# A change to a kernel

A Trainium2 kernel in raw Bass. Each change is traced through the code before it is run; then its result is given, and at the end why.

## The inputs

From the reference program:

~~~python
kernel_name = 'mk_decoder_postln_d1_seqx_r8_646e5b'
~~~

The reference program's inputs, by name, type and shape:

~~~text
x: float32 [32, 64, 128]
ctx_1024: float32 [32, 64, 128]
L0_attn_w_qkv: float32 [128, 384]
L0_attn_b_qkv: float32 [384]
L0_attn_w_out: float32 [128, 128]
L0_attn_b_out: float32 [128]
L0_xattn_Wq: float32 [128, 128]
L0_xattn_Wk: float32 [128, 128]
L0_xattn_Wv: float32 [128, 128]
L0_ffn_clip_x: float32 [1]
L0_ffn_clip_down: float32 [1]
L0_ffn_w_gate: float32 [352, 128]
L0_ffn_w_up: float32 [352, 128]
L0_ffn_w_down: float32 [128, 352]
~~~

## The kernel

This version passes the check below. Parts that the changes do not touch are left out, as marked.

~~~python
from contextlib import ExitStack
import concourse.bass as bass
from concourse import mybir
F32 = mybir.dt.float32
BF16 = mybir.dt.bfloat16
ALU = mybir.AluOpType
ACT = mybir.ActivationFunctionType
AX = mybir.AxisListType
P = 128
B, T, C = 32, 64, 128
H, HD = 16, 8
PAIRS = B // 2
GROUPS = 4
GP = PAIRS // GROUPS
GT = 2 * GP * T
STAGES = 2 * GROUPS
TILES = B * T // P
I_FF = 352
CHUNKS = [128, 128, 96]
SCALE = float(HD) ** -0.5
QMAX = 127.0
ROUND = 1.5 * 2.0 ** 23
EPS = 1e-5
TERMS = 6
PIECES = 3
ROWS = TERMS * 2 * HD
MROWS = 2 * PIECES
KW, QW = GT * 2, GT
SMAX = 8
MAX_AFTER = [(0, 1), (2, 3), (4, 5), (6, 7)] + [()] * 4
def is_self(G):
    return G < GROUPS
# ... lines 33 to 55 left out
NORMS = [4] * (2 * GROUPS - 1) + [2] * 2 + [4] * 4
NORM_X2 = GROUPS
NORM_OUT = 2 * GROUPS + 1
def misc_units():
    order = []
    order.extend([("k", 0), ("q", 0), ("v", 0), ("bias", 0), ("k", 1), ("q", 1), ("max", 0), ("k", 2), ("q", 2), ("v", 1)])
    for G in range(STAGES):
        for i in range(9):
            order.extend(name for name, at in side_work(G) if at == i)
    order.extend([("x2Ta", 0), ("x2Tb", 0), ("xmaxT", 0), ("xmaxB", 0)])
    return {name: n for n, name in enumerate(order)}
def decoder_layer(nc, xT, ctxT, x_lane, w_qkv, b_qk, b_v, w_out, b_out, w_cross, clip_x, clip_down,
                  w_gate, w_up, w_down, ident, causal, ones_rows, out):
    unit = misc_units()
    with ExitStack() as ctx:
        def sb(name, shape, dt=F32):
            return ctx.enter_context(nc.sbuf_tensor(name, shape, dt))
        def ps(name, shape):
            return ctx.enter_context(nc.psum_tensor(name, shape, F32))
        def sem(name):
            return ctx.enter_context(nc.semaphore(name))
        k_dram = nc.dram_tensor("k_pieces", (STAGES, PIECES, 2, P, KW // 2), BF16, kind="Internal").ap()
        q_dram = nc.dram_tensor("q_pieces", (STAGES, PIECES, 2, P, QW // 2), BF16, kind="Internal").ap()
        m_dram = nc.dram_tensor("max_pieces", (STAGES, 2, PIECES, 32, P), BF16, kind="Internal").ap()
        XT = sb("XT", [P, GROUPS, GT])
        CT = sb("CT", [P, GROUPS, GT])
        X1T = sb("X1T", [P, GROUPS, GT])
        X0 = sb("X0", [P, 2, PAIRS // 2, C])
        X1 = sb("X1", [P, 2, PAIRS // 2, C])
        X2 = sb("X2", [P, 2, PAIRS // 2, C])
        X2T = XT[:].rearrange("p g x -> p (g x)")
# ... lines 87 to 89 left out
        KP = sb("k_cut", [P, PIECES, KW], BF16)
        QP = sb("q_cut", [P, PIECES, QW], BF16)
        qf, kf = sb("q_full", [P, GT]), sb("k_full", [P, GT])
        mx = sb("neg_max", [P, 64])
        MP = sb("max_split", [64, PIECES, P], BF16)
        m_rest = sb("max_rest", [64, P])
        PT = [sb(f"probs{i}", [P, GT]) for i in range(4)]
        OT = sb("att_lanes", [P, 2, 16, 32])
        rsum = sb("sum_inverse", [P, 2, 16, 2])
        ON = sb("att_norm", [P, 4, C])
        AT = sb("att_T", [P, GT])
        stats, mv = sb("stats", [P, 4, 6]), sb("mean_var", [P, 2, 4, 2])
        rstd, shift, minus_half = sb("rstd", [P, 2, 4]), sb("minus_mean_rstd", [P, 2, 4]), sb("minus_half", [P, 4])
        var_eps, neg_mean = sb("var_eps", [P, 2, 4]), sb("neg_mean", [P, 2, 4])
        Wqkv, Wout, Wx = sb("Wqkv", [P, 3 * C]), sb("Wout", [P, C]), sb("Wx", [P, 3 * C])
# ... lines 105 to 110 left out
        WGU, WD = sb("w_gate_up", [P, 6, C]), sb("w_down", [P, I_FF])
# ... lines 112 to 115 left out
        ones = sb("ones", [P, P])
        xmax, gmax = sb("x_absmax", [P, GROUPS + 1]), sb("abs_max", [P, 4])
        hmax = sb("h_absmax", [P, 12])
        qscale = sb("q_scale", [P, 4])
        gu_scale = sb("gu_scale", [P, 6])
        magic, spare = sb("magic", [P, 1]), sb("spare", [P, 1])
        Xq = sb("Xq", [P, TILES * P], BF16)
        act_silu = PT[0:2]
        h_all = kst[0][:].bitcast(F32).rearrange("p (t x) -> p t x", x=GT)
        h_more = kst[1][:].bitcast(F32).rearrange("p (t x) -> p t x", x=GT)
        hq = kst[2][:].rearrange("p (t x) -> p t x", x=GT)
        h_round = [qst[i][:].bitcast(F32) for i in range(2)]
        def h_of(n):
            return h_all[:, n, :] if n < 8 else h_more[:, n - 8, :]
        SM = [ps(f"scores_max{i}", [P, 512]) for i in range(2)]
        SE = [ps(f"scores_exp{i}", [P, 512]) for i in range(2)]
        OP = [ps(f"att{i}", [P, 512]) for i in range(2)]
        MI = [ps(f"misc{i}", [P, 512]) for i in range(2)]
        xt_in = [sem(f"xt_in{g}") for g in range(GROUPS)]
        ct_in = [sem(f"ct_in{g}") for g in range(GROUPS)]
        w_in, ident_in, x0_in, wx_in, bias_in, ffn_in = (
            sem(n) for n in ("w_in", "ident_in", "x0_in", "wx_in", "bias_in", "ffn_in"))
        ones_in = sem("ones_in")
        consts_set = sem("consts_set")
# ... lines 140 to 146 left out
        smax_ready, smax_free = sem("smax_ready"), sem("smax_free")
        sexp_ready, exp_done, pv_done = sem("sexp_ready"), sem("exp_done"), sem("pv_done")
        att_free = sem("att_free")
        k_split, q_split = sem("k_split"), sem("q_split")
        k_stored, q_stored = sem("k_stored"), sem("q_stored")
        stack_in = [sem(f"stack_in{i}") for i in range(3)]
        mp_ready, mp_stored = sem("mp_ready"), sem("mp_stored")
        max_in = [sem(f"max_in{i}") for i in range(3)]
        on_ready = sem("on_ready")
        var_ready = sem("var_ready")
        rstd_ready = sem("rstd_ready")
        pool_step = sem("pool_step")
        normed = sem("normed")
        y_scaled, out_sum = sem("y_scaled"), sem("out_sum")
        wq_ready = sem("wq_ready")
        sig_exp = sem("sig_exp")
        gmax_ready = sem("gmax_ready")
        qscale_ready = sem("qscale_ready")
        round_done, xq_ready = sem("round_done"), sem("xq_ready")
        gate_ready, silu_done, h_done = sem("gate_ready"), sem("silu_done"), sem("h_done")
        hround_done, hq_ready = sem("hround_done"), sem("hq_ready")
        down_ready = sem("down_ready")
        stored = sem("stored")
        dve_step = sem("dve_step")
        block = ctx.enter_context(nc.Block())
        def group_tiles(x, g, us=(0, 1)):
            return [x[:, b, 2 * g + u, :] for b in range(2) for u in us]
        def norm_tiles(n):
            if n < NORM_X2:
                return group_tiles(X1, n)
            if n < NORM_X2 + GROUPS - 1:
                return group_tiles(X2, n - NORM_X2)
            if n < NORM_OUT:
                return group_tiles(X2, GROUPS - 1, (n - NORM_OUT + 2,))
            flat = X1[:].rearrange("p b u c -> p (b u) c")
            return [flat[:, 4 * (n - NORM_OUT) + i, :] for i in range(4)]
        def wait_read(engine, name):
            engine.wait_ge(misc_free[unit[name] % 2], unit[name] // 2 + 1)
        def pairs(x):
            return x[:].rearrange("p (n b t) -> p n b t", b=2, n=GP)
        def by_half(t):
            return QP[:, t, :].rearrange("p (b n t) -> p n b t", b=2, n=GP)
        def diagonal(t):
            base = KP[:, t, :]
            return bass.AP(base.tensor, base.offset, [list(base.ap[0]), [P, GP], [GP * P + T, 2], [1, T]])
        def copy_x2t(read, name, g, u0, u1):
            m = read(name)
            cols = X2T.rearrange("c (b u x) -> c b u x", b=2, x=P)[:, :, 2 * g + u0:2 * g + u1, :]
            mm = nc.scalar.activation(cols, m[:, 0:2 * P * (u1 - u0)].rearrange("c (b u x) -> c b u x", b=2, x=P), ACT.Copy)
            mm.then_inc(misc_free[unit[name] % 2], 1)
        @block.sync
        def _(sp):
# ... lines 199 to 203 left out
            def load_ones(i):
                sp.dma_start(kst[i][ROWS:P, :].rearrange("r (n x) -> r n x", x=4 * P),
                             ones_rows.bitcast(BF16).rearrange("r (n x) -> r n x", n=1).to_broadcast((P - ROWS, GP * H // 4, 4 * P))
                             ).then_inc(ones_in, 16)
            load_ones(0)
            sp.dma_start(XT[:, 1], xT[:, 1]).then_inc(xt_in[1], 16)
            def store_k(G):
                sp.wait_ge(k_split, G + 1)
                sp.dma_start(k_dram[G].rearrange("t b p x -> p (t b) x"),
                             KP[:].rearrange("p t (b x) -> p (t b) x", b=2)).then_inc(k_stored, 16)
            def store_q(G):
                sp.wait_ge(q_split, G + 1)
                sp.dma_start(q_dram[G].rearrange("t b p x -> p (t b) x"),
                             QP[:].rearrange("p t (b x) -> p (t b) x", b=2)).then_inc(q_stored, 16)
            def load_k(G):
                sp.wait_ge(k_stored, 16 * (G + 1))
                if G >= 3:
                    sp.wait_ge(sexp_ready, 8 * (G - 2))
                kd = k_dram[G].rearrange("t b (d h) x -> (t b d) (h x)", h=H)
                row = 0
                for pieces in (3, 2, 1):
                    n = pieces * 2 * HD
                    sp.dma_start(kst[G % 3][row:row + n, :], kd[0:n]).then_inc(stack_in[G % 3], 16)
                    row += n
            def load_q(G):
                sp.wait_ge(q_stored, 16 * (G + 1))
                qd = q_dram[G].rearrange("t b (d h) x -> (t b d) (h x)", h=H)
                for r, piece in enumerate((0, 0, 0, 1, 1, 2)):
                    sp.dma_start(qst[G % 3][16 * r:16 * r + 16, :],
                                 qd[16 * piece:16 * piece + 16]).then_inc(stack_in[G % 3], 16)
            def move_max(G):
                sp.wait_ge(mp_ready, G + 1)
                for b in range(2):
                    sp.dma_start(m_dram[G, b].rearrange("t r x -> r t x"),
                                 MP[32 * b:32 * b + 32]).then_inc(mp_stored, 16)
                sp.wait_ge(mp_stored, 32 * (G + 1))
                sp.dma_start(qst[G % 3][ROWS:ROWS + MROWS, :],
                             m_dram[G].rearrange("b t r x -> (b t) (r x)")).then_inc(max_in[G % 3], 16)
            for G in range(2):
                store_k(G)
                store_q(G)
                load_k(G)
                load_q(G)
                sp.dma_start(XT[:, G + 2], xT[:, G + 2]).then_inc(xt_in[G + 2], 16)
                load_ones(G + 1)
            move_max(0)
            store_k(2)
            for G in range(STAGES):
                if 1 <= G < GROUPS:
                    sp.dma_start(CT[:, G], ctxT[:, G]).then_inc(ct_in[G], 16)
                if G == 1:
                    for src, slots, last in ((w_gate, 0, 4), (w_up, 2, 5)):
                        sp.dma_start(WGU[:, slots:slots + 2, :],
                                     src[0:256].rearrange("(n p) c -> p n c", p=P)).then_inc(ffn_in, 16)
                        sp.dma_start(WGU[0:96, last, :], src[256:I_FF]).then_inc(ffn_in, 16)
                    sp.dma_start(WD[:], w_down).then_inc(ffn_in, 16)
                    sp.dma_start(clips[:, 0:1], clip_x.partition_broadcast(P)).then_inc(ffn_in, 16)
                    sp.dma_start(clips[:, 1:2], clip_down.partition_broadcast(P)).then_inc(ffn_in, 16)
                if G + 2 < STAGES:
                    load_k(G + 2)
                    store_q(G + 2)
                    load_q(G + 2)
                if G + 1 < STAGES:
                    move_max(G + 1)
                if G == 0:
                    sp.dma_start(X0[:].rearrange("p b u c -> p (b u) c"), x_lane).then_inc(x0_in, 16)
                    sp.dma_start(CT[:, 0], ctxT[:, 0]).then_inc(ct_in[0], 16)
                if G + 3 < STAGES:
                    store_k(G + 3)
            for n in range(4):
                sp.wait_ge(normed, NORM_OUT + n + 1)
                sp.dma_start(out[:, 4 * n:4 * n + 4], X1[:].rearrange("p b u c -> p (b u) c")[:, 4 * n:4 * n + 4]
                             ).then_inc(stored, 16)
            sp.wait_ge(stored, 64)
        CONSTS = 4 + 3 + 6
        @block.gpsimd
        def _(pool):
            nc.gpsimd.memset(KP[:], 0.0).then_inc(consts_set, 1)
            nc.gpsimd.memset(ones[:], 1.0).then_inc(consts_set, 1)
            nc.gpsimd.memset(minus_half[:], -0.5).then_inc(consts_set, 1)
            nc.gpsimd.memset(magic[:], ROUND).then_inc(consts_set, 1)
            for i in range(3):
                nc.gpsimd.memset(vbd[i][:], 0.0).then_inc(consts_set, 1)
            pool.wait_ge(consts_set, CONSTS - 6)
            for n in range(6):
                i, b = n // 2, n % 2
                nc.gpsimd.memset(vbd[i][64 * b:64 * b + 64, :, :, 16 + b:17 + b], 1.0).then_inc(consts_set, 1)
                pool.wait_ge(consts_set, CONSTS - 5 + n)
            def clear_rows(G):
                if G >= 3:
                    pool.wait_ge(sexp_ready, 8 * (G - 2))
                nc.gpsimd.memset(qst[G % 3][ROWS:P, :].bitcast(F32), 0.0).then_inc(rows_clear, 1)
                pool.wait_ge(rows_clear, G + 1)
            for G in range(3):
                clear_rows(G)
            pool.wait_ge(x0_in, 16)
            pool.wait_ge(bias_ready, 1)
            for n in range(4):
                t = X0[:, n // 2, 4 * (n % 2):4 * (n % 2) + 4, :]
                nc.gpsimd.tensor_tensor(t, t, bo[:].rearrange("p (n c) -> p n c", n=1).to_broadcast((P, 4, C)),
                                        ALU.add).then_inc(bias_added, 1)
            def norm_factors(n):
                k, tiles = n % 2, slice(0, NORMS[n])
                pool.wait_ge(var_ready, n + 1)
                if n >= 2:
                    pool.wait_ge(normed, n - 1)
                nc.gpsimd.tensor_tensor(rstd[:, k, tiles], var_eps[:, k, tiles], minus_half[:, tiles],
                                        ALU.pow).then_inc(pool_step, 1)
                pool.wait_ge(pool_step, n + 1)
                nc.gpsimd.tensor_tensor(shift[:, k, tiles], neg_mean[:, k, tiles], rstd[:, k, tiles],
                                        ALU.mult).then_inc(rstd_ready, 1)
                pool.wait_ge(rstd_ready, n + 1)
            for G in range(STAGES):
                if 3 <= G + 1 < STAGES:
                    clear_rows(G + 1)
                if G >= 1:
                    norm_factors(G - 1)
            norm_factors(STAGES - 1)
            norm_factors(STAGES)
            x1f, x2f = (x[:].rearrange("p b u c -> p (b u) c") for x in (X1, X2))
            for n in range(4):
                pool.wait_ge(y_scaled, n + 1)
                t = x1f[:, 4 * n:4 * n + 4, :]
                nc.gpsimd.tensor_tensor(t, t, x2f[:, 4 * n:4 * n + 4, :], ALU.add).then_inc(out_sum, 1)
                norm_factors(NORM_OUT + n)
        @block.tensor
        def _(pe):
            def claim(name):
                n = unit[name]
                if n >= 2:
                    pe.wait_ge(misc_free[n % 2], n // 2)
                return MI[n % 2]
            def project_k(G):
                if G == 0:
                    pe.wait_ge(w_in, 32)
                if G == GROUPS:
                    pe.wait_ge(wx_in, 32)
                g = G % GROUPS
                w, x = (Wqkv, XT) if is_self(G) else (Wx, CT)
                pe.wait_ge((xt_in if is_self(G) else ct_in)[g], 16)
                m = claim(("k", G))
                nc.tensor.matmul(m[:], w[:, C:2 * C], x[:, g], start=True, stop=True).then_inc(misc_ready, 1)
            def project_q(G):
                g = G % GROUPS
                w, x = (Wqkv, XT) if is_self(G) else (Wx, X1T)
                m = claim(("q", G))
                if not is_self(G):
                    wait_read(pe, ("x1T", g))
                nc.tensor.matmul(m[:], w[:, 0:C], x[:, g], start=True, stop=True).then_inc(misc_ready, 1)
            def project_v(G):
                g = G % GROUPS
                w, x = (Wqkv, XT) if is_self(G) else (Wx, CT)
                m = claim(("v", G))
                for bp in range(GP):
                    mm = nc.tensor.matmul(m[:, bp * C:(bp + 1) * C], x[:, g, bp * P:(bp + 1) * P],
                                          w[:, 2 * C:3 * C], start=True, stop=True)
                mm.then_inc(misc_ready, 1)
            def bias_row():
                m = claim(("bias", 0))
                pe.wait_ge(wx_in, 32)
                pe.wait_ge(bv_ready, 1)
                nc.tensor.matmul(m[:, 0:C], bv_cols[:], Wout[:], start=True, stop=True).then_inc(misc_ready, 1)
# ... lines 366 to 390 left out
            def max_rows(G):
                m = claim(("max", G))
                pe.wait_ge(smax_free, SMAX * (G + 1))
                nc.tensor.transpose(m[0:64, 0:P], mx[:], idf[:]).then_inc(misc_ready, 1)
# ... lines 395 to 433 left out
            def transposes(name, waits, tiles):
                m = claim(name)
                for s, v in waits:
                    pe.wait_ge(s, v)
                for i, t in enumerate(tiles):
                    mm = nc.tensor.transpose(m[:, i * P:(i + 1) * P], t, idf[:])
                mm.then_inc(misc_ready, 1)
            def out_projection(g):
                m = claim(("y", g))
                wait_read(pe, ("attT", g))
                for t in range(4):
                    mm = nc.tensor.matmul(m[:, t * C:(t + 1) * C],
                                          AT[:, t * P:(t + 1) * P], Wout[:], start=True, stop=True)
                mm.then_inc(misc_ready, 1)
# ... lines 448 to 513 left out
            def spread_max(m_row, m_col, source, step):
                pe.wait_ge(gmax_ready, step)
                nc.tensor.transpose(m_row, source, idf[:]).then_inc(misc_ready, 1)
                pe.wait_ge(gmax_ready, step + 1)
                nc.tensor.matmul(m_col, ones[0:1, :], gmax[0:1, 1:2] if step == 1 else gmax[0:1, 3:4],
                                 start=True, stop=True).then_inc(misc_ready, 1)
# ... lines 520 to 522 left out
            for n in range(12):
                tc, ic = n // 3, n % 3
                rows = CHUNKS[ic]
                if ic == 0:
                    pe.wait_ge(xq_ready, tc + 1)
                if n == 0:
                    wait_read(pe, ("wguT", 0))
# ... lines 530 to 537 left out
            for n in range(4):
                pe.wait_ge(hq_ready, n + 1)
                if n == 0:
                    wait_read(pe, ("wdT", 0))
# ... lines 542 to 548 left out
        def _(act):
            def read(name):
                act.wait_ge(misc_ready, unit[name] + 1)
                return MI[unit[name] % 2]
            def take_k(G):
                if G == 0:
                    act.wait_ge(w_in, 32)
                    act.wait_ge(consts_set, 1)
                if G >= 1:
                    act.wait_ge(k_split, G)
                    act.wait_ge(k_stored, 16 * G)
                bias = bqk[:, 1:2] if is_self(G) else 0.0
                m = read(("k", G))
                nc.scalar.activation(diagonal(0), pairs(m), ACT.Identity, bias=bias)
                nc.scalar.activation(kf[:], m[:], ACT.Identity, bias=bias).then_inc(misc_free[unit[("k", G)] % 2], 1)
            def take_q(G):
                if G >= 1:
                    act.wait_ge(q_split, G)
                    act.wait_ge(q_stored, 16 * G)
                bias = bqk[:, 0:1] if is_self(G) else 0.0
                m = read(("q", G))
                nc.scalar.activation(by_half(0), pairs(m), ACT.Identity, bias=bias)
                nc.scalar.activation(qf[:], m[:], ACT.Identity, bias=bias).then_inc(misc_free[unit[("q", G)] % 2], 1)
            def place_v(G):
                m = read(("v", G))
                if G == 0:
                    act.wait_ge(consts_set, CONSTS)
                if G >= 3:
                    act.wait_ge(pv_done, 8 * (G - 2))
                for b in range(2):
                    half = slice(64 * b, 64 * b + 64)
                    mm = nc.scalar.activation(
                        vbd[G % 3][half].rearrange("p n h x -> p (n h) x")[:, :, 8 * b:8 * b + 8],
                        m[half, :].rearrange("p (n d) -> p n d", d=HD), ACT.Copy)
                mm.then_inc(misc_free[unit[("v", G)] % 2], 1)
            def exps(G, i):
                n = 8 * G + i
                act.wait_ge(sexp_ready, n + 1)
                if n >= 4:
                    act.wait_ge(pv_done, n - 3)
                nc.scalar.activation(PT[n % 4][:], SE[n % 2][:], ACT.Exp, scale=SCALE).then_inc(exp_done, 1)
            def normalise(n):
                act.wait_ge(rstd_ready, n + 1)
                for t, x in enumerate(norm_tiles(n)):
                    mm = nc.scalar.activation(x, x, ACT.Identity, bias=shift[:, n % 2, t:t + 1],
                                              scale=rstd[:, n % 2, t:t + 1])
                mm.then_inc(normed, 1)
            act.dma_start(Wout[:], w_out).then_inc(wx_in, 16)
            act.dma_start(Wx[:], w_cross).then_inc(wx_in, 16)
# ... lines 598 to 607 left out
            for G in range(STAGES):
                for i in range(9):
# ... lines 610 to 613 left out
                    for (kind, g), at in side_work(G):
# ... lines 615 to 622 left out
                        elif kind == "attT":
                            m = read(("attT", g))
                            for t in range(4):
                                b, u = t // 2, t % 2
                                src = m[:, b * 256:(b + 1) * 256].rearrange("c (h n q) -> c n h q", n=GP, h=2)
                                mm = nc.scalar.activation(
                                    AT[:, t * P:(t + 1) * P].rearrange("c (h q a) -> c a h q", a=2, h=2),
                                    src[:, 2 * u:2 * u + 2], ACT.Copy)
                            mm.then_inc(misc_free[unit[("attT", g)] % 2], 1)
                        elif kind == "x1T":
# ... lines 633 to 637 left out
                            mm.then_inc(misc_free[unit[("x1T", g)] % 2], 1)
                        elif kind == "x2T":
                            copy_x2t(read, ("x2T", g), g - GROUPS, 0, 2)
                        elif kind == "wguT":
                            m = read(("wguT", 0))
# ... lines 643 to 646 left out
                            mb = m[:].bitcast(BF16)
                            nc.scalar.activation(WdT[:, 0:2, :], mb[:, 0:2 * P].rearrange("p (n c) -> p n c", n=2), ACT.Copy)
                            mm = nc.scalar.activation(WdT[0:96, 2, :], mb[0:96, 2 * P:3 * P], ACT.Copy)
                            mm.then_inc(misc_free[unit[("wdT", 0)] % 2], 1)
                    if G == 3 and i == 0:
                        act.wait_ge(ffn_in, 16 * 7)
                        nc.scalar.activation(sig[:], clips[:], ACT.Exp, scale=-1.0).then_inc(sig_exp, 1)
            nc.scalar.activation(spare[:], magic[:], ACT.Silu)
            for u, name in enumerate(("x2Ta", "x2Tb")):
                normalise(STAGES - 1 + u)
                copy_x2t(read, (name, 0), GROUPS - 1, u, u + 1)
            act.wait_ge(qscale_ready, 1)
            for n in range(4):
                nc.scalar.activation(h_round[n // 2][:, (n % 2) * 512:(n % 2 + 1) * 512], X2T[:, n * 512:(n + 1) * 512],
                                     ACT.Identity, bias=magic[:], scale=qscale[:, 1:2]).then_inc(round_done, 1)
            for n in range(12):
                rows, ic = CHUNKS[n % 3], n % 3
                slot = (0, 1, 4)[ic]
                act.wait_ge(gate_ready, n + 1)
                if n >= 2:
                    act.wait_ge(h_done, n - 1)
                nc.scalar.activation(act_silu[n % 2][0:rows, :], SM[n % 2][0:rows, :], ACT.Silu,
                                     scale=gu_scale[0:rows, slot:slot + 1]).then_inc(silu_done, 1)
            act.wait_ge(qscale_ready, 2)
            for n in range(4):
                for j in range(3 * n, 3 * n + 3):
                    rows = CHUNKS[j % 3]
                    nc.scalar.activation(h_of(j)[0:rows, :], h_of(j)[0:rows, :], ACT.Identity, bias=magic[0:rows, :],
                                         scale=qscale[0:rows, 3:4]).then_inc(hround_done, 1)
            for n in range(4):
                normalise(NORM_OUT + n)
        @block.vector
        def _(dve):
            steps = [0]
            V = nc.vector
            def chained(ins):
                steps[0] += 1
                ins.then_inc(dve_step, 1)
                dve.wait_ge(dve_step, steps[0])
            def read(name):
                dve.wait_ge(misc_ready, unit[name] + 1)
                return MI[unit[name] % 2]
            def split(G, name):
                wait_read(dve, (name, G))
                full, piece = (qf, by_half) if name == "q" else (kf, diagonal)
                chained(V.tensor_tensor(pairs(full), pairs(full), piece(0), ALU.subtract))
                chained(V.tensor_copy(piece(1), pairs(full)))
                V.tensor_tensor(piece(2), pairs(full), piece(1), ALU.subtract).then_inc(q_split if name == "q" else k_split, 1)
            def reduce_max(G, first, last):
                for i in range(first, last):
                    u, h0 = i // 4, 4 * (i % 4)
                    n = SMAX * G + i
                    dve.wait_ge(smax_ready, n + 1)
                    if i == 0 and G >= 1:
                        dve.wait_ge(misc_ready, unit[("max", G - 1)] + 1)
                    dst = mx[:].rearrange("p (b h u) -> p h b u", h=H, u=2)[:, h0:h0 + 4, :, u]
                    V.tensor_reduce(dst, SM[n % 2][:].rearrange("p (h b k) -> p h b k", h=4, b=2), AX.X, ALU.max,
                                    negate=True).then_inc(smax_free, 1)
            def split_max(G):
                m = read(("max", G))
                if G >= 1:
                    dve.wait_ge(mp_stored, 32 * G)
                chained(V.tensor_copy(MP[:, 0, :], m[0:64, 0:P]))
                mm = V.tensor_tensor(m_rest[:], m[0:64, 0:P], MP[:, 0, :], ALU.subtract)
                mm.then_inc(misc_free[unit[("max", G)] % 2], 1)
                wait_read(dve, ("max", G))
                chained(V.tensor_copy(MP[:, 1, :], m_rest[:]))
                V.tensor_tensor(MP[:, 2, :], m_rest[:], MP[:, 1, :], ALU.subtract).then_inc(mp_ready, 1)
            def take_att(G, bank):
                dve.wait_ge(pv_done, 8 * G + (7 + bank if is_self(G) else 4 * (bank + 1)))
                if is_self(G):
                    src = OP[bank][:].rearrange("p (n q) -> p n q", q=32)
                else:
                    src = OP[bank][:].rearrange("p (a m q) -> p q m a", a=2, m=16)
                V.transpose(OT[:, bank], src).then_inc(att_free, 1)
                dve.wait_ge(att_free, 2 * G + bank + 1)
            def normalise_self(g):
                t = OT[:].rearrange("p n m x -> p (n m) x")
                r = rsum[:].rearrange("p n m x -> p (n m) x")
                chained(V.reciprocal(r, t[:, :, 16:18]))
                if g >= 1:
                    dve.wait_ge(misc_ready, unit[("attT", g - 1)] + 1)
                on = ON[:].rearrange("p (b q) (h d) -> p b q h d", b=2, d=HD)
                for q in range(2):
                    for b in range(2):
                        src = OT[:].rearrange("p n (h q) x -> p q (n h) x", q=2)[:, q, :, 8 * b:8 * b + 8]
                        inv = rsum[:].rearrange("p n (h q) x -> p q (n h) x", q=2)[:, q, :, b:b + 1]
                        mm = V.tensor_tensor(on[:, b, q], src, inv.to_broadcast((P, H, HD)), ALU.mult)
                mm.then_inc(on_ready, 1)
            def moments(n):
                for t, x in enumerate(norm_tiles(n)):
                    mm = V.bn_stats(stats[:, t, :], x)
                if n >= 2:
                    dve.wait_ge(rstd_ready, n - 1)
                chained(mm)
                k, tiles = n % 2, slice(0, NORMS[n])
                for t in range(NORMS[n]):
                    mm = V.bn_aggr(mv[:, k, t, :], stats[:, t, :])
                chained(mm)
                V.tensor_scalar(neg_mean[:, k, tiles], mv[:, k, tiles, 0], -1.0, None, ALU.mult)
                V.tensor_scalar(var_eps[:, k, tiles], mv[:, k, tiles, 1], EPS, None, ALU.add).then_inc(var_ready, 1)
            def group(x, g):
                return x[:, :, 2 * g:2 * g + 2, :].rearrange("p b u c -> p b (u c)")
            def finish_self(g):
                m = read(("y", g))
                if g == 0:
                    dve.wait_ge(bias_added, 4)
                mm = V.tensor_tensor(group(X1, g), m[:].rearrange("p (b x) -> p b x", b=2), group(X0, g), ALU.add)
                mm.then_inc(misc_free[unit[("y", g)] % 2], 1)
                wait_read(dve, ("y", g))
                moments(g)
            def finish_cross(g, n, us=(0, 1)):
                u0, u1 = us[0], us[-1] + 1
                t = OT[:, u0:u1].rearrange("p u q x -> p (u q) x")
                r = rsum[:, u0:u1].rearrange("p u q x -> p (u q) x")
                chained(V.reciprocal(r, t[:, :, 16:18]))
                for b in range(2):
                    mm = V.tensor_tensor(X2[:, b, 2 * g + u0:2 * g + u1, :].rearrange("p u (q d) -> p (u q) d", d=HD),
                                         t[:, :, 8 * b:8 * b + 8],
                                         r[:, :, b:b + 1].to_broadcast((P, 16 * len(us), HD)), ALU.mult)
                chained(mm)
                x1, x2 = (x[:, :, 2 * g + u0:2 * g + u1, :].rearrange("p b u c -> p b (u c)") for x in (X1, X2))
                chained(V.tensor_tensor(x2, x2, x1, ALU.add))
                moments(n)
            def abs_max(g, n, us=(0, 1)):
                dve.wait_ge(normed, n + 1)
                x = X2[:, :, 2 * g + us[0]:2 * g + us[-1] + 1, :].rearrange("p b u c -> p b (u c)")
                return V.tensor_reduce(xmax[:, n - NORM_X2:n - NORM_X2 + 1], x, AX.XY, ALU.max, apply_absolute_value=True)
            def quantise_weights():
                dve.wait_ge(ffn_in, 16 * 7)
                parts = [(slice(0, P), slice(0, 4)), (slice(0, 96), slice(4, 6))]
                for r, s in parts:
                    V.tensor_reduce(wmax[r, s], WGU[r, s, :], AX.X, ALU.max, apply_absolute_value=True)
                chained(V.tensor_reduce(wmax[:, 6:7], WD[:], AX.X, ALU.max, apply_absolute_value=True))
                for r, s in parts + [(slice(0, P), slice(6, 7))]:
                    mm = V.tensor_scalar(wscale[r, s], wmax[r, s], 1.0 / QMAX, None, ALU.mult)
                chained(mm)
                for r, s in parts + [(slice(0, P), slice(6, 7))]:
                    mm = V.reciprocal(winv[r, s], wscale[r, s])
                chained(mm)
                for slot in range(6):
                    r = slice(0, P) if slot < 4 else slice(0, 96)
                    mm = V.tensor_scalar(WGU[r, slot, :], WGU[r, slot, :], winv[r, slot:slot + 1], ROUND, ALU.mult, ALU.add)
                mm = V.tensor_scalar(WD[:], WD[:], winv[:, 6:7], ROUND, ALU.mult, ALU.add)
                chained(mm)
                for w in [WGU[r, s, :] for r, s in parts] + [WD[:]]:
                    mm = V.tensor_scalar(w, w, ROUND + QMAX, ROUND - QMAX - 1, ALU.min, ALU.max)
                chained(mm)
                for q, w in [(WGUq[r, s, :], WGU[r, s, :]) for r, s in parts]:
                    V.tensor_scalar(q, w, ROUND, None, ALU.subtract).then_inc(wq_ready, 1)
                V.tensor_scalar(WDq[:], WD[:], ROUND, None, ALU.subtract)
                V.tensor_scalar(diag[:], idf[:], wscale[:, 6:7], None, ALU.mult).then_inc(wq_ready, 1)
            def clamp(dst, src, src_ready, first, done, every):
                for n in range(len(dst) + 1):
                    if n < len(dst):
                        dve.wait_ge(src_ready, first + n + 1)
                        steps[0] += 1
                        V.tensor_scalar(dst[n], src[n], ROUND + QMAX, ROUND, ALU.min, ALU.subtract).then_inc(dve_step, 1)
                    if n >= 1:
                        dve.wait_ge(dve_step, steps[0] - (n < len(dst)))
                        mm = V.tensor_scalar(dst[n - 1], dst[n - 1], -QMAX - 1, None, ALU.max)
                        if n % every == 0:
                            mm.then_inc(done, 1)
            dve.wait_ge(ident_in, 32)
            V.tensor_copy(idb[:], idf[:]).then_inc(masks_set, 1)
            for i, m in enumerate((mask_max, mask_exp)):
                V.tensor_copy(m[:].rearrange("p (n t) -> p n t", t=T),
                              causal_f[:, i:i + 1, :].to_broadcast((P, 8, T))).then_inc(masks_set, 1)
            dve.wait_ge(bias_in, 32)
            V.tensor_scalar(bv_cols[:], idf[:], 0.0, bv[:], ALU.mult, ALU.add).then_inc(bv_ready, 1)
            split(0, "k")
            split(0, "q")
            m = read(("bias", 0))
            mm = V.tensor_tensor(bo[:], bo[:], m[:, 0:C], ALU.add)
            mm.then_inc(misc_free[unit[("bias", 0)] % 2], 1)
            V.engine_nop().then_inc(bias_ready, 1)
            split(1, "k")
# ... lines 824 to 827 left out
            for G in range(STAGES):
# ... lines 829 to 840 left out
                if 2 <= G < STAGES - 2:
                    split(G + 2, "q")
                if G + 1 < STAGES:
                    reduce_max(G + 1, 4, 8)
                    split_max(G + 1)
                if G >= 1:
                    if is_self(G - 1):
                        finish_self(G - 1)
                    else:
                        finish_cross(G - 1 - GROUPS, G - 1)
                if G + 3 < STAGES:
                    split(G + 3, "k")
                if not is_self(G):
                    take_att(G, 0)
                if G - 2 >= GROUPS:
                    abs_max(G - 2 - GROUPS, G - 2)
                if G == 1:
                    quantise_weights()
                if G == 2:
                    m = read(("wds", 0))
                    V.tensor_copy(wd_row[:], m[:, 0:C]).then_inc(misc_free[unit[("wds", 0)] % 2], 1)
                if G == 3:
                    dve.wait_ge(sig_exp, 1)
                    chained(V.tensor_scalar(sig[:], sig[:], 1.0, None, ALU.add))
                    chained(V.reciprocal(sig[:], sig[:]))
            finish_cross(GROUPS - 1, STAGES - 1, (0,))
            take_att(STAGES - 1, 1)
            abs_max(GROUPS - 2, STAGES - 2)
            finish_cross(GROUPS - 1, STAGES, (1,))
            abs_max(GROUPS - 1, STAGES - 1, (0,))
            chained(abs_max(GROUPS - 1, STAGES, (1,)))
            V.tensor_reduce(gmax[:, 0:1], xmax[:], AX.X, ALU.max).then_inc(gmax_ready, 1)
            m_row = read(("xmaxT", 0))
            V.tensor_reduce(gmax[0:1, 1:2], m_row[0:1, 0:P], AX.X, ALU.max).then_inc(gmax_ready, 1)
            m_col = read(("xmaxB", 0))
            chained(V.tensor_scalar(qscale[:, 0:1], m_col[:, 0:1], sig[:, 0:1], 1.0 / QMAX, ALU.mult, ALU.mult))
            V.reciprocal(qscale[:, 1:2], qscale[:, 0:1]).then_inc(qscale_ready, 1)
            for r, s in ((slice(0, P), slice(0, 4)), (slice(0, 96), slice(4, 6))):
                chained(V.tensor_scalar(gu_scale[r, s], wscale[r, s], qscale[r, 0:1], None, ALU.mult))
            clamp([Xq[:, n * 512:(n + 1) * 512] for n in range(4)],
                  [h_round[n // 2][:, (n % 2) * 512:(n % 2 + 1) * 512] for n in range(4)], round_done, 0, xq_ready, 1)
            V.memset(hmax[:], 0.0)
            chained(V.memset(gmax[:, 2:3], 0.0))
            for n in range(13):
                if n < 12:
                    rows, slot = CHUNKS[n % 3], (2, 3, 5)[n % 3]
                    dve.wait_ge(silu_done, n + 1)
                    V.scalar_tensor_tensor(h_of(n)[0:rows, :], SE[n % 2][0:rows, :], gu_scale[0:rows, slot:slot + 1],
                                           act_silu[n % 2][0:rows, :], ALU.mult, ALU.mult).then_inc(h_done, 1)
                if n >= 1:
                    rows = CHUNKS[(n - 1) % 3]
                    dve.wait_ge(h_done, n)
                    mm = V.tensor_reduce(hmax[0:rows, n - 1:n], h_of(n - 1)[0:rows, :], AX.X, ALU.max,
                                         apply_absolute_value=True)
            chained(mm)
            V.tensor_reduce(gmax[:, 2:3], hmax[:], AX.X, ALU.max).then_inc(gmax_ready, 1)
            dve.wait_ge(misc_ready, len(unit) + 1)
            V.tensor_reduce(gmax[0:1, 3:4], m_row[0:1, P:2 * P], AX.X, ALU.max).then_inc(gmax_ready, 1)
            dve.wait_ge(misc_ready, len(unit) + 2)
            chained(V.tensor_scalar(qscale[:, 2:3], m_col[:, 1:2], sig[:, 1:2], 1.0 / QMAX, ALU.mult, ALU.mult))
            V.reciprocal(qscale[:, 3:4], qscale[:, 2:3]).then_inc(qscale_ready, 1)
            chained(V.tensor_scalar(wd_row[:], wd_row[:], qscale[:, 2:3], None, ALU.mult))
            down_banks = [OP[0], OP[1], SM[0], SM[1]]
            x1f = X1[:].rearrange("p b u c -> p (b u) c")
            def quantise_h(n):
                units = range(3 * n, 3 * n + 3)
                clamp([hq[0:CHUNKS[j % 3], j, :] for j in units], [h_of(j)[0:CHUNKS[j % 3], :] for j in units],
                      hround_done, 3 * n, hq_ready, 3)
            def scale_y(n):
                dve.wait_ge(down_ready, n + 1)
                V.tensor_tensor(x1f[:, 4 * n:4 * n + 4, :], down_banks[n][:].rearrange("p (n c) -> p n c", c=C),
                                wd_row[:].rearrange("p (n c) -> p n c", n=1).to_broadcast((P, 4, C)),
                                ALU.mult).then_inc(y_scaled, 1)
            def out_moments(n):
                dve.wait_ge(out_sum, n + 1)
                moments(NORM_OUT + n)
            quantise_h(0)
            quantise_h(1)
            scale_y(0)
            quantise_h(2)
            scale_y(1)
            out_moments(0)
            quantise_h(3)
            scale_y(2)
            out_moments(1)
            scale_y(3)
            out_moments(2)
            out_moments(3)
def kernel(x, ctx_1024, L0_attn_w_qkv, L0_attn_b_qkv, L0_attn_w_out, L0_attn_b_out, L0_xattn_Wq, L0_xattn_Wk,
           L0_xattn_Wv, L0_ffn_clip_x, L0_ffn_clip_down, L0_ffn_w_gate, L0_ffn_w_up, L0_ffn_w_down):
    import numpy as np
    import concourse.bacc as bacc
    from concourse.bass_utils import run_bass_kernel_spmd as run
    def by_group(a):
        a = np.asarray(a).reshape(2, GROUPS, GP, T, C)
        return a.transpose(4, 1, 2, 0, 3).reshape(C, GROUPS, GT)
    def by_channel(w):
        return np.asarray(w).reshape(C, H, HD).transpose(0, 2, 1).reshape(C, C)
    x_lane = np.asarray(x).reshape(TILES, 2, T, C).transpose(2, 1, 0, 3).reshape(P, TILES, C)
    wqkv = [np.asarray(L0_attn_w_qkv)[:, i * C:(i + 1) * C] for i in range(3)]
    wx = [np.asarray(w).T for w in (L0_xattn_Wq, L0_xattn_Wk, L0_xattn_Wv)]
    b = np.asarray(L0_attn_b_qkv)
    key, query = np.arange(T)[None, :], np.arange(P)[:, None] % T
    below = np.float32(-1e30)
    causal = np.stack([np.where(key > query, below, 0), np.where(query > key, below, 0)], 1).astype(np.float32)
    ones_rows = np.zeros((P - ROWS, 4, 2, T), np.uint16)
    ones_rows[0:PIECES, :, 0], ones_rows[PIECES:MROWS, :, 1] = 0x3F80, 0x3F80
    given = {
        "xT": by_group(x), "ctxT": by_group(ctx_1024), "x_lane": x_lane, "w_qkv": np.concatenate([by_channel(wqkv[0]), by_channel(wqkv[1]), wqkv[2]], 1),
        "b_qk": b[:2 * C].reshape(2, H, HD).transpose(2, 1, 0).reshape(C, 2), "b_v": b[2 * C:].reshape(C, 1),
        "w_out": L0_attn_w_out, "b_out": L0_attn_b_out,
        "w_cross": np.concatenate([by_channel(wx[0]), by_channel(wx[1]), wx[2]], 1),
        "clip_x": L0_ffn_clip_x, "clip_down": L0_ffn_clip_down,
        "w_gate": L0_ffn_w_gate, "w_up": L0_ffn_w_up, "w_down": L0_ffn_w_down,
        "ident": np.eye(P, dtype=np.float32), "causal": causal,
        "ones_rows": ones_rows.reshape(P - ROWS, 8 * T),
    }
    nc = bacc.Bacc("TRN2", target_bir_lowering=False, num_devices=1)
    arrays = {f"in_{n}": np.ascontiguousarray(a) for n, a in given.items()}
    args = [nc.dram_tensor(n, a.shape, mybir.dt.from_np(a.dtype), kind="ExternalInput").ap() for n, a in arrays.items()]
    args.append(nc.dram_tensor("out_lane", (P, TILES, C), F32, kind="ExternalOutput").ap())
    decoder_layer(nc, *args)
    got = np.asarray(run(nc, [arrays], core_ids=[0]).results[0]["out_lane"])
    return got.reshape(T, 2, TILES, C).transpose(2, 1, 0, 3).reshape(B, T, C)
~~~

## The check

Each version is built for the chip and then run in the instruction-level simulator with its race detector on. The run must end, and the outputs must be finite and agree with the reference within bounds. A version can fail by a data race, a semaphore race, a deadlock, NaN or inf, wrong values, a read of memory that it has not written, or a refusal by the build. The simulator fills memory that was never written with NaN and refuses most reads of bytes that still belong to an earlier tile. The race detector takes semaphore waits and drains, with what follows from them, as order. Queue order serves between TensorE's matmuls and transposes, except in the row-tile case below; on another engine it does not order a compute instruction's write after an earlier compute instruction's read, whatever the distance. It also counts as data races, when nothing orders them, two engines on one PSUM bank and 32-partition quadrant, reads included; two matmuls from different row tiles of one tiling mode into one bank and quadrant; and two Pool instructions in which different Q7 cores both read or both write the same 16 partitions, the cores being counted from each operand's start partition. A wait on an engine's compute instruction covers its earlier compute instructions. Most reads of SBUF or PSUM bytes last written under another tensor's name are refused, padding included.

## Change 1, to the kernel above

~~~diff
--- before.py
+++ after.py
@@ -249,6 +249,9 @@
             move_max(0)
             store_k(2)
             for G in range(STAGES):
+                if G == 0:
+                    sp.dma_start(X0[:].rearrange("p b u c -> p (b u) c"), x_lane).then_inc(x0_in, 16)
+                    sp.dma_start(CT[:, 0], ctxT[:, 0]).then_inc(ct_in[0], 16)
                 if 1 <= G < GROUPS:
                     sp.dma_start(CT[:, G], ctxT[:, G]).then_inc(ct_in[G], 16)
                 if G == 1:
@@ -265,9 +268,6 @@
                     load_q(G + 2)
                 if G + 1 < STAGES:
                     move_max(G + 1)
-                if G == 0:
-                    sp.dma_start(X0[:].rearrange("p b u c -> p (b u) c"), x_lane).then_inc(x0_in, 16)
-                    sp.dma_start(CT[:, 0], ctxT[:, 0]).then_inc(ct_in[0], 16)
                 if G + 3 < STAGES:
                     store_k(G + 3)
             for n in range(4):
@@ -321,11 +321,12 @@
             norm_factors(STAGES - 1)
             norm_factors(STAGES)
             x1f, x2f = (x[:].rearrange("p b u c -> p (b u) c") for x in (X1, X2))
-            for n in range(4):
+            for n in range(2):
                 pool.wait_ge(y_scaled, n + 1)
                 t = x1f[:, 4 * n:4 * n + 4, :]
                 nc.gpsimd.tensor_tensor(t, t, x2f[:, 4 * n:4 * n + 4, :], ALU.add).then_inc(out_sum, 1)
-                norm_factors(NORM_OUT + n)
+            for n in range(NORM_OUT, len(NORMS)):
+                norm_factors(n)
         @block.tensor
         def _(pe):
             def claim(name):
@@ -656,7 +657,7 @@
                 normalise(STAGES - 1 + u)
                 copy_x2t(read, (name, 0), GROUPS - 1, u, u + 1)
             act.wait_ge(qscale_ready, 1)
-            for n in range(4):
+            for n in range(1, 4):
                 nc.scalar.activation(h_round[n // 2][:, (n % 2) * 512:(n % 2 + 1) * 512], X2T[:, n * 512:(n + 1) * 512],
                                      ACT.Identity, bias=magic[:], scale=qscale[:, 1:2]).then_inc(round_done, 1)
             for n in range(12):
@@ -669,11 +670,10 @@
                                      scale=gu_scale[0:rows, slot:slot + 1]).then_inc(silu_done, 1)
             act.wait_ge(qscale_ready, 2)
             for n in range(4):
-                for j in range(3 * n, 3 * n + 3):
-                    rows = CHUNKS[j % 3]
-                    nc.scalar.activation(h_of(j)[0:rows, :], h_of(j)[0:rows, :], ACT.Identity, bias=magic[0:rows, :],
-                                         scale=qscale[0:rows, 3:4]).then_inc(hround_done, 1)
-            for n in range(4):
+                for j in (3 * n, 3 * n + 1):
+                    nc.scalar.activation(h_of(j), h_of(j), ACT.Identity, bias=magic[:],
+                                         scale=qscale[:, 3:4]).then_inc(hround_done, 1)
+            for n in range(3):
                 normalise(NORM_OUT + n)
         @block.vector
         def _(dve):
@@ -796,10 +796,13 @@
                     V.tensor_scalar(q, w, ROUND, None, ALU.subtract).then_inc(wq_ready, 1)
                 V.tensor_scalar(WDq[:], WD[:], ROUND, None, ALU.subtract)
                 V.tensor_scalar(diag[:], idf[:], wscale[:, 6:7], None, ALU.mult).then_inc(wq_ready, 1)
-            def clamp(dst, src, src_ready, first, done, every):
+            def round_to(x, src, scale):
+                chained(V.tensor_scalar(x, src, scale, ROUND, ALU.mult, ALU.add))
+            def clamp(dst, src, src_ready, counts, done, every):
                 for n in range(len(dst) + 1):
                     if n < len(dst):
-                        dve.wait_ge(src_ready, first + n + 1)
+                        if counts[n]:
+                            dve.wait_ge(src_ready, counts[n])
                         steps[0] += 1
                         V.tensor_scalar(dst[n], src[n], ROUND + QMAX, ROUND, ALU.min, ALU.subtract).then_inc(dve_step, 1)
                     if n >= 1:
@@ -850,10 +853,10 @@
                         finish_cross(G - 1 - GROUPS, G - 1)
                 if G + 3 < STAGES:
                     split(G + 3, "k")
+                if G - 2 >= GROUPS:
+                    abs_max(G - 2 - GROUPS, G - 2)
                 if not is_self(G):
                     take_att(G, 0)
-                if G - 2 >= GROUPS:
-                    abs_max(G - 2 - GROUPS, G - 2)
                 if G == 1:
                     quantise_weights()
                 if G == 2:
@@ -865,8 +868,8 @@
                     chained(V.reciprocal(sig[:], sig[:]))
             finish_cross(GROUPS - 1, STAGES - 1, (0,))
             take_att(STAGES - 1, 1)
+            finish_cross(GROUPS - 1, STAGES, (1,))
             abs_max(GROUPS - 2, STAGES - 2)
-            finish_cross(GROUPS - 1, STAGES, (1,))
             abs_max(GROUPS - 1, STAGES - 1, (0,))
             chained(abs_max(GROUPS - 1, STAGES, (1,)))
             V.tensor_reduce(gmax[:, 0:1], xmax[:], AX.X, ALU.max).then_inc(gmax_ready, 1)
@@ -875,10 +878,13 @@
             m_col = read(("xmaxB", 0))
             chained(V.tensor_scalar(qscale[:, 0:1], m_col[:, 0:1], sig[:, 0:1], 1.0 / QMAX, ALU.mult, ALU.mult))
             V.reciprocal(qscale[:, 1:2], qscale[:, 0:1]).then_inc(qscale_ready, 1)
+            dve.wait_ge(qscale_ready, 1)
+            wait_read(dve, ("x2T", GROUPS))
+            round_to(h_round[0][:, 0:512], X2T[:, 0:512], qscale[:, 1:2])
             for r, s in ((slice(0, P), slice(0, 4)), (slice(0, 96), slice(4, 6))):
                 chained(V.tensor_scalar(gu_scale[r, s], wscale[r, s], qscale[r, 0:1], None, ALU.mult))
             clamp([Xq[:, n * 512:(n + 1) * 512] for n in range(4)],
-                  [h_round[n // 2][:, (n % 2) * 512:(n % 2 + 1) * 512] for n in range(4)], round_done, 0, xq_ready, 1)
+                  [h_round[n // 2][:, (n % 2) * 512:(n % 2 + 1) * 512] for n in range(4)], round_done, range(4), xq_ready, 1)
             V.memset(hmax[:], 0.0)
             chained(V.memset(gmax[:, 2:3], 0.0))
             for n in range(13):
@@ -899,18 +905,26 @@
             dve.wait_ge(misc_ready, len(unit) + 2)
             chained(V.tensor_scalar(qscale[:, 2:3], m_col[:, 1:2], sig[:, 1:2], 1.0 / QMAX, ALU.mult, ALU.mult))
             V.reciprocal(qscale[:, 3:4], qscale[:, 2:3]).then_inc(qscale_ready, 1)
+            dve.wait_ge(qscale_ready, 2)
             chained(V.tensor_scalar(wd_row[:], wd_row[:], qscale[:, 2:3], None, ALU.mult))
             down_banks = [OP[0], OP[1], SM[0], SM[1]]
             x1f = X1[:].rearrange("p b u c -> p (b u) c")
             def quantise_h(n):
-                units = range(3 * n, 3 * n + 3)
+                units = (3 * n + 2, 3 * n, 3 * n + 1)
+                x = h_of(3 * n + 2)[0:CHUNKS[2], :]
+                round_to(x, x, qscale[0:CHUNKS[2], 3:4])
                 clamp([hq[0:CHUNKS[j % 3], j, :] for j in units], [h_of(j)[0:CHUNKS[j % 3], :] for j in units],
-                      hround_done, 3 * n, hq_ready, 3)
+                      hround_done, (0, 2 * n + 1, 2 * n + 2), hq_ready, 3)
+            x2f = X2[:].rearrange("p b u c -> p (b u) c")
             def scale_y(n):
                 dve.wait_ge(down_ready, n + 1)
                 V.tensor_tensor(x1f[:, 4 * n:4 * n + 4, :], down_banks[n][:].rearrange("p (n c) -> p n c", c=C),
                                 wd_row[:].rearrange("p (n c) -> p n c", n=1).to_broadcast((P, 4, C)),
                                 ALU.mult).then_inc(y_scaled, 1)
+            def add_x2(n):
+                dve.wait_ge(y_scaled, n + 1)
+                t = x1f[:, 4 * n:4 * n + 4, :]
+                V.tensor_tensor(t, t, x2f[:, 4 * n:4 * n + 4, :], ALU.add).then_inc(out_sum, 1)
             def out_moments(n):
                 dve.wait_ge(out_sum, n + 1)
                 moments(NORM_OUT + n)
@@ -921,11 +935,18 @@
             scale_y(1)
             out_moments(0)
             quantise_h(3)
+            out_moments(1)
             scale_y(2)
-            out_moments(1)
+            add_x2(2)
+            out_moments(2)
             scale_y(3)
-            out_moments(2)
+            add_x2(3)
             out_moments(3)
+            n = len(NORMS) - 1
+            dve.wait_ge(pool_step, n + 1)
+            for t, x in enumerate(norm_tiles(n)):
+                mm = V.tensor_scalar(x, x, mv[:, n % 2, t, 0:1], rstd[:, n % 2, t:t + 1], ALU.subtract, ALU.mult)
+            mm.then_inc(normed, 1)
 def kernel(x, ctx_1024, L0_attn_w_qkv, L0_attn_b_qkv, L0_attn_w_out, L0_attn_b_out, L0_xattn_Wq, L0_xattn_Wk,
            L0_xattn_Wv, L0_ffn_clip_x, L0_ffn_clip_down, L0_ffn_w_gate, L0_ffn_w_up, L0_ffn_w_down):
     import numpy as np
~~~

### Trace

1. Hunks in order:
 - SP: the loads of `X0` and `CT[:, 0]` (semaphores `x0_in`, `ct_in[0]`) move to the head of trip G == 0.
 - Pool: adds only n = 0, 1 on `x1f`, incrementing `out_sum`, then `norm_factors` 9 to 12.
 - ACT: `h_round` pieces 1 to 3 only (`round_done`); `h_of(j)` for j = 3n, 3n+1 (`hround_done`); final `normalise` for n = 9, 10, 11 (`normed`).
 - DVE: `round_to`; `clamp` takes a `counts` list; `abs_max` goes before `take_att(G, 0)`; `finish_cross(..., (1,))` goes before `abs_max(GROUPS - 2, ...)`.
 - DVE: first piece of `h_round[0]` from `X2T[:, 0:512]`; waits on `qscale_ready`; `quantise_h` rounds chunk 3n+2 itself.
 - DVE: `add_x2(2)`, `add_x2(3)` (`out_sum`), and a last normalise that increments `normed`.

2. SP loads. `X0` and `CT` have their own SBUF names and these DMAs carry no wait. Readers are Pool at `pool.wait_ge(x0_in, 16)` and PE at `ct_in[g]`, 16. Both counts are unchanged. Moving the issue earlier overwrites nothing, since neither buffer has another user before it. Closed.

3. `out_sum` has two incrementing engines now. Can different increments meet one wait? Pool gives values 1 and 2 after `y_scaled` 1 and 2. DVE order is `out_moments(0)` (wait 1), `quantise_h(3)`, `out_moments(1)` (wait 2), `scale_y(2)`, `add_x2(2)` giving 3, `out_moments(2)` (wait 3), `scale_y(3)`, `add_x2(3)` giving 4, `out_moments(3)` (wait 4). Each DVE increment comes after DVE has waited for 2, so both Pool increments lie before it. `dve.wait_ge(out_sum, n + 1)` in `out_moments(1)` closes this one.

4. `add_x2` data. `scale_y(n)` writes `x1f` tiles and increments `y_scaled`; `add_x2` waits for n + 1, so the same-engine read is ordered. `X2` was last written by ACT in `normalise(8)`, and `abs_max(3, 8)` waited for `normed` 9. Operands are SBUF fp32 on VectorE, which is legal. No fault.

5. First rounding piece. `round_done` gets 1, 2, 3 from ACT for n = 1, 2, 3; `counts` is 0, 1, 2, 3, and piece 0 is chained on DVE. The counts agree. `wait_read(dve, ("x2T", GROUPS))` names only unit g = 4, which fills `X2T` columns for group 0, that is u = 0, 1 in each half b. Columns 0:512 are b = 0, u = 0 to 3, so group 1 from `("x2T", 5)` is needed too. Is that copy ordered? DVE has already passed `dve.wait_ge(normed, n + 1)` with n = 8, so `normed` 9. On ACT that increment belongs to `normalise(8)`, after the whole stage loop that holds the `x2T` copies. A wait on an engine's compute instruction covers its earlier compute instructions, so the columns are written. The narrow name is harmless.

6. `h_round[0]` aliases `qst[0]`, whose last attention stage is G = 6. DVE waited for `pv_done` of stage 7 in `take_att(STAGES - 1, 1)`, which lies after the stage 6 exponentials and their score matmuls. `qscale[:, 1:2]` is read as a scalar after `dve.wait_ge(qscale_ready, 1)`. The Trainium skill's VectorE page warns that an unwaited statistic is read stale, and this wait covers it. ACT writes other columns. Closed.

7. `quantise_h`. ACT emits two increments per n: 2n+1 and 2n+2, with j = 3n, 3n+1, both of 128 rows. `counts` is (0, 2n+1, 2n+2) against units (3n+2, 3n, 3n+1). For n = 0: 0, 1, 2; n = 1: 0, 3, 4; n = 3: 0, 7, 8, the total being 8. Chunk 3n+2 has 96 rows, was written by DVE and read by the max reduce, which ended in `chained(mm)`; `round_to` runs after `dve.wait_ge(qscale_ready, 2)`. In `clamp`, `n % every` with every = 3 increments `hq_ready` once, on the last unit. Correct.

8. Moved `abs_max(G - 2 - GROUPS, G - 2)` at G = 6 waits for `normed` 5 before `take_att(6, 0)`. Could ACT's `normalise(4)` need `take_att(6, 0)`? Its factors come from Pool at trip G = 5 after DVE's `finish_cross(0, 4)`, issued at DVE trip 5. The ACT place of that normalise falls in lines left out, so that part of the schedule is undecided. Nothing printed forms a cycle. The moved `finish_cross(3, 8, (1,))` waits only on `rstd_ready` 7 inside `moments(8)`, and `abs_max` is not an input to it.

9. Tail waits. `NORMS` has 7 + 2 + 4 = 13 entries and `NORM_OUT` is 9, so n runs to 12. `moments(11)` needs `rstd_ready` 10, `moments(12)` needs 11. Pool's `norm_factors(11)` waits `normed` 10, `norm_factors(12)` waits `var_ready` 13 and `normed` 11. ACT supplies 10 and 11 through `normalise(9)` and `normalise(10)`. No cycle.

10. Last normalise on DVE. It computes (x - mean) * rstd with `mv[:, 0, t, 0:1]` and `rstd[:, 0, t:t + 1]`. `pool_step` 13 is the completion of the `pow` for n = 12, so `rstd` is written. `mv[:, 0]` was chained in `moments(12)`. Values are right, on flat tiles 12 to 15, which ACT no longer touches.

11. `normed` now has two incrementing engines. ACT brings it to 12 through `normalise(11)`; DVE adds one with `mm.then_inc(normed, 1)`. SP waits for 10, 11, 12, 13. Is the DVE increment ordered after ACT's twelfth? DVE's gate is `dve.wait_ge(pool_step, n + 1)` with value 13. Behind it stands Pool's `pool.wait_ge(normed, n - 1)`, which for n = 12 asks for 11 only. That proves `normalise(10)` done and says nothing of `normalise(11)`. DVE's own `moments(12)` waits `rstd_ready` 11, a Pool increment, which says nothing either.

12. Is there another path from `normalise(11)` to DVE? ACT's `normalise(11)` waits `rstd_ready` 12, which Pool posts before `norm_factors(12)`. Thus `normalise(11)` and the chain for n = 12 both start from the same Pool instruction and run apart. No later DVE or Pool instruction waits for `normed` 12. With `normed` at 11 from ACT, the DVE increment can make it 12.

13. Consequence at SP: `sp.wait_ge(normed, NORM_OUT + n + 1)` with n = 2 asks for 12. It can be met by ACT's `normalise(11)` or by DVE's last instruction. If DVE comes first, the store of `X1` tiles 8 to 11 reads while ACT still writes them. Before the change all thirteen increments came from ACT in order, so one increment met each wait. The unordered pair exists in every schedule, even one where ACT happens to finish first.

14. Weighing: step 8 leaves a remote unknown in unseen lines. Steps 3 to 7 and 10 close. Steps 11 to 13 stand on printed lines alone: the wait for 12 on `normed` can be met by increments of two unordered engines. The forecast is a failure as a semaphore race; the possible overlap on `X1` follows only from it.

Verdict before the run: it fails with a semaphore race (chance of passing: 5 in 100).

### Result

The version failed with a semaphore race.

~~~text
SemaphoreRace: DVE (I-3807) increments semaphore 146:normed from 12 to 13 and is not ordered after SP (I-245)'s wait for it >= 12, which can be met by Activation (I-3000) (incremented it to 12) and also by this update: on hardware the wait may pass after either.
~~~

## Trying a fix

Steps 11 to 13 found this fault. In the message, DVE (I-3807) is the last normalise raising `normed` from 12 to 13, Activation (I-3000) is `normalise(11)`, and SP (I-245) waits for tiles 8 to 11. DVE must wait for 12 before incrementing.

~~~diff
--- before.py
+++ after.py
@@ -945,4 +945,5 @@
             n = len(NORMS) - 1
             dve.wait_ge(pool_step, n + 1)
+            dve.wait_ge(normed, n)
             for t, x in enumerate(norm_tiles(n)):
                 mm = V.tensor_scalar(x, x, mv[:, n % 2, t, 0:1], rstd[:, n % 2, t:t + 1], ALU.subtract, ALU.mult)
~~~

With n = 12, only ACT's twelve increments can meet the new wait, so DVE's thirteenth follows the increments SP counts for 12. `normalise(11)` needs `rstd_ready` 12, which Pool posts without this DVE instruction, so no cycle appears. The `out_sum` handover is already ordered by the wait for 2. The remaining risk is a second fault that the first one hid; the printed tail shows none. Chance of passing: 92 in 100.

The patched version passed the check.

The pass confirms that the wait orders DVE's increment of `normed`; it was not run on a chip. "DVE must wait for 12 before incrementing" is too strong: a separate semaphore for the last store would also do. The fault is cured with more order than needed: the wait holds all four `tensor_scalar` instructions, giving up their overlap with `normalise(11)`. Only the last one, with the increment, needs it.

## Why change 1 failed

The check names a semaphore race as a failure. Here, where every increment of `normed` is 1, an increment that a wait does not count must be ordered after that wait or after the increments that the wait counts; the message names DVE's thirteenth, which is ordered after neither for SP's wait for 12. In the first kernel the same SP line was safe because all 13 increments came from ACT, whose queue the Trainium skill's PSUM page calls strict FIFO.

A chip is exposed too: engines run in parallel and synchronise only through semaphores (overview page). If DVE came first, tiles 8 to 11 could be stored while `normalise(11)` still writes them. That order was not run.

The trace in hindsight. The forecast of the trace was right. Step 11 decided it, and steps 12 and 13 followed it to the pair the message names.

Step 2 leaves out a reader of `X0`: DVE reads it in `finish_self`, behind `dve.wait_ge(bias_added, 4)` and so after Pool's wait on `x0_in`. Its conclusion stands.

Step 12 has false words: "both start from the same Pool instruction". In the chain for n = 12, only Pool's `pow` and what depends on it follow `rstd_ready` 12, by `pool.wait_ge(rstd_ready, n + 1)` at the end of `norm_factors(11)`. DVE's `moments(12)` waits `rstd_ready` 11 and can begin earlier. The conclusion, that the two run apart, stands.

Step 8 left ACT's place for `normalise(4)` open on left-out lines. The patched version passed with the moved `abs_max` unchanged, which settles that doubt for the simulator. The possible `X1` overlap of steps 13 and 14 is closed by the new wait: SP's third store can no longer be released by DVE's increment in place of ACT's. No second fault showed.

To carry over. When a change moves any of a series of increments to another engine but keeps the shared counting semaphore, check for each wait that does not count the moved increment that this increment is ordered after that wait, or after the increments that the wait counts; here the gate proved 11 where the wait needed 12.
